# Early source-row gathers started during setup, setup scratch moved to other buffers, and the list-search schedule rearranged

A Trainium2 kernel in raw Bass, reviewed for correctness before it was run.

## The reference

~~~python
import numpy as np
import jax
import jax.numpy as jnp
def _softmax(x, axis=-1):
    return jax.nn.softmax(x, axis=axis)
def _gelu(x):
    return jax.nn.gelu(x, approximate=True)
def _silu(x):
    return jax.nn.silu(x)
def _sigmoid(x):
    return jax.nn.sigmoid(x)
def _layernorm(x, axis=-1, eps=1e-05):
    m = jnp.mean(x, axis=axis, keepdims=True)
    v = jnp.var(x, axis=axis, keepdims=True)
    return (x - m) / jnp.sqrt(v + eps)
def _scatter_add(tgt, idx, src, axis=0):
    return tgt.at[idx].add(src)
def _segment_sum(src, seg, n):
    return jax.ops.segment_sum(src, seg, n)
kernel_name = 'mk_gnn_preln_d4_gnn_r8_1c03f0'
def setup_inputs(seed: int=0):
    np.random.seed(seed)
    _w = jnp.asarray
    def _rec_inputs():
        import jax
        import jax.numpy as jnp
        _gk = jax.random.key(seed)
        x = -0.000202 + 1 * jax.random.normal(jax.random.fold_in(_gk, 1), (12500, 64), jnp.float32)
        src = jax.random.randint(jax.random.fold_in(_gk, 2), (200000,), 0, 12500, jnp.int32)
        dst = jnp.minimum((12500 * jax.random.uniform(jax.random.fold_in(_gk, 3), (200000,)) ** 2.0).astype(jnp.int32), 99999)
        _o = jnp.argsort(dst, stable=True)
        src = src[_o]
        dst = dst[_o]
        edge_attr_32 = -9.77346e-05 + 0.999888 * jax.random.normal(jax.random.fold_in(_gk, 13), (200000, 32), jnp.float32)
        edge_type_16 = jax.random.randint(jax.random.fold_in(_gk, 15), (200000,), 0, 16, jnp.int32)
        return (x, src, dst, edge_attr_32, edge_type_16)
    x, src, dst, edge_attr_32, edge_type_16 = _rec_inputs()
    def _L0_gnn_setup():
        import jax, jax.numpy as jnp
        import numpy as np
        N_NODES = 12500
        N_EDGES = 125000
        IN_FEAT = 64
        OUT_FEAT = 64
        NUM_RELS = 16
        key = jax.random.key(seed)
        ks = jax.random.split(key, 7)
        xavier = np.sqrt(2.0) * np.sqrt(6.0 / (IN_FEAT + OUT_FEAT))
        feat = jax.random.normal(ks[0], (N_NODES, IN_FEAT), dtype=jnp.float32)
        weight = jax.random.uniform(ks[1], (NUM_RELS, IN_FEAT, OUT_FEAT), dtype=jnp.float32, minval=-xavier, maxval=xavier)
        h_bias = jnp.zeros((OUT_FEAT,), dtype=jnp.float32)
        loop_weight = jax.random.uniform(ks[2], (IN_FEAT, OUT_FEAT), dtype=jnp.float32, minval=-xavier, maxval=xavier)
        src = jax.random.randint(ks[3], (N_EDGES,), 0, N_NODES, dtype=jnp.int32)
        dst = jax.random.randint(ks[4], (N_EDGES,), 0, N_NODES, dtype=jnp.int32)
        etype = jax.random.randint(ks[5], (N_EDGES,), 0, NUM_RELS, dtype=jnp.int32)
        return {'feat': feat, 'weight': weight, 'h_bias': h_bias, 'loop_weight': loop_weight, 'src': src, 'dst': dst, 'etype': etype}
    _L0_gnn_all = _L0_gnn_setup()
    _L0_gnn_in = {k: v for k, v in _L0_gnn_all.items() if k in ('weight', 'h_bias', 'loop_weight')}
    del _L0_gnn_all
    def _L1_gnn_setup():
        import jax, jax.numpy as jnp
        import numpy as np
        N_NODES = 12500
        key = jax.random.key(seed)
        k1, k2, k3, k4, k5 = jax.random.split(key, 5)
        feature = jax.random.normal(k1, (N_NODES, 64), dtype=jnp.float32)
        src = jax.random.randint(k2, (200000,), 0, N_NODES, dtype=jnp.int64)
        dst = jax.random.randint(k3, (200000,), 0, N_NODES, dtype=jnp.int64)
        W = jax.random.normal(k4, (64, 128), dtype=jnp.float32) * 0.05
        b = jax.random.normal(k5, (64,), dtype=jnp.float32) * 0.05
        return {'feature': feature, 'src': src, 'dst': dst, 'W': W, 'b': b}
    _L1_gnn_all = _L1_gnn_setup()
    _L1_gnn_in = {k: v for k, v in _L1_gnn_all.items() if k in ('W', 'b')}
    del _L1_gnn_all
    def _L2_gnn_setup():
        import jax, jax.numpy as jnp
        import numpy as np
        N_NODES = 12500
        N_EDGES = 200000
        NODE_F = 64
        EDGE_F = 32
        OUT_F = 64
        HIDDEN = 2 * OUT_F
        IN_F = 2 * NODE_F + EDGE_F
        key = jax.random.key(seed)
        ks = jax.random.split(key, 8)
        nodes = jax.random.normal(ks[0], (N_NODES, NODE_F), dtype=jnp.float32)
        edges = jax.random.normal(ks[1], (N_EDGES, EDGE_F), dtype=jnp.float32)
        senders = jax.random.randint(ks[2], (N_EDGES,), 0, N_NODES, dtype=jnp.int32)
        receivers = jax.random.randint(ks[3], (N_EDGES,), 0, N_NODES, dtype=jnp.int32)
        W1 = jax.random.normal(ks[4], (IN_F, HIDDEN), dtype=jnp.float32) / np.sqrt(IN_F)
        b1 = jnp.zeros((HIDDEN,), dtype=jnp.float32)
        W2 = jax.random.normal(ks[5], (HIDDEN, OUT_F), dtype=jnp.float32) / np.sqrt(HIDDEN)
        b2 = jnp.zeros((OUT_F,), dtype=jnp.float32)
        Wn = jax.random.normal(ks[6], (NODE_F, OUT_F), dtype=jnp.float32) / np.sqrt(NODE_F)
        bn = jnp.zeros((OUT_F,), dtype=jnp.float32)
        return {'nodes': nodes, 'edges': edges, 'senders': senders, 'receivers': receivers, 'W1': W1, 'b1': b1, 'W2': W2, 'b2': b2, 'Wn': Wn, 'bn': bn}
    _L2_gnn_all = _L2_gnn_setup()
    _L2_gnn_in = {k: v for k, v in _L2_gnn_all.items() if k in ('W1', 'b1', 'W2', 'b2', 'Wn', 'bn')}
    del _L2_gnn_all
    def _L3_gnn_setup():
        import jax, jax.numpy as jnp
        import numpy as np
        N = 12500
        E = 200000
        ENC_EDGE = 32
        ENC_NODE = 64
        HIDDEN = 128
        key = jax.random.key(seed)
        ks = jax.random.split(key, 8)
        x = jax.random.normal(ks[0], (N, ENC_NODE), dtype=jnp.float32)
        edge_index = jax.random.randint(ks[1], (2, E), 0, N, dtype=jnp.int64)
        edge_attr = jax.random.normal(ks[2], (E, ENC_EDGE), dtype=jnp.float32)
        u = jax.random.normal(ks[3], (256, ENC_NODE), dtype=jnp.float32)
        batch = jax.random.randint(ks[4], (N,), 0, 256, dtype=jnp.int64)
        in1 = ENC_EDGE + ENC_NODE
        lim1 = float(np.sqrt(6.0 / (in1 + HIDDEN)))
        W1 = jax.random.uniform(ks[5], (in1, HIDDEN), minval=-lim1, maxval=lim1, dtype=jnp.float32)
        b1 = jnp.full((HIDDEN,), 0.01, dtype=jnp.float32)
        in2 = HIDDEN + ENC_NODE
        lim2 = float(np.sqrt(6.0 / (in2 + ENC_NODE)))
        W2 = jax.random.uniform(ks[6], (in2, ENC_NODE), minval=-lim2, maxval=lim2, dtype=jnp.float32)
        b2 = jnp.full((ENC_NODE,), 0.01, dtype=jnp.float32)
        return {'x': x, 'edge_index': edge_index, 'edge_attr': edge_attr, 'u': u, 'batch': batch, 'W1': W1, 'b1': b1, 'W2': W2, 'b2': b2}
    _L3_gnn_all = _L3_gnn_setup()
    _L3_gnn_in = {k: v for k, v in _L3_gnn_all.items() if k in ('u', 'W1', 'b1', 'W2', 'b2')}
    del _L3_gnn_all
    return {'x': x, 'src': src, 'dst': dst, 'edge_attr_32': edge_attr_32, 'edge_type_16': edge_type_16, 'L0_gnn_weight': _L0_gnn_in['weight'], 'L0_gnn_h_bias': _L0_gnn_in['h_bias'], 'L0_gnn_loop_weight': _L0_gnn_in['loop_weight'], 'L1_gnn_W': _L1_gnn_in['W'], 'L1_gnn_b': _L1_gnn_in['b'], 'L2_gnn_W1': _L2_gnn_in['W1'], 'L2_gnn_b1': _L2_gnn_in['b1'], 'L2_gnn_W2': _L2_gnn_in['W2'], 'L2_gnn_b2': _L2_gnn_in['b2'], 'L2_gnn_Wn': _L2_gnn_in['Wn'], 'L2_gnn_bn': _L2_gnn_in['bn'], 'L3_gnn_u': _L3_gnn_in['u'], 'L3_gnn_W1': _L3_gnn_in['W1'], 'L3_gnn_b1': _L3_gnn_in['b1'], 'L3_gnn_W2': _L3_gnn_in['W2'], 'L3_gnn_b2': _L3_gnn_in['b2']}
def reference(x, src, dst, edge_attr_32, edge_type_16, L0_gnn_weight, L0_gnn_h_bias, L0_gnn_loop_weight, L1_gnn_W, L1_gnn_b, L2_gnn_W1, L2_gnn_b1, L2_gnn_W2, L2_gnn_b2, L2_gnn_Wn, L2_gnn_bn, L3_gnn_u, L3_gnn_W1, L3_gnn_b1, L3_gnn_W2, L3_gnn_b2):
    import jax
    import jax.numpy as jnp
    def _L0_gnn_ref(feat, weight, h_bias, loop_weight, src, dst, etype):
        import jax, jax.numpy as jnp
        import numpy as np
        N_NODES = 12500
        N_EDGES = 125000
        IN_FEAT = 64
        OUT_FEAT = 64
        NUM_RELS = 16
        xproj = jnp.einsum('ni,rio->rno', feat, weight)
        m = xproj[etype, src]
        agg = jax.ops.segment_sum(m, dst, num_segments=feat.shape[0])
        return agg + h_bias + feat @ loop_weight
    def _L1_gnn_ref(feature, src, dst, W, b):
        import jax, jax.numpy as jnp
        import numpy as np
        N_NODES = 12500
        agg = jax.ops.segment_sum(feature[src], dst, num_segments=feature.shape[0])
        h = jnp.concatenate([feature, agg], axis=1)
        return h @ W.T + b
    def _L2_gnn_ref(nodes, edges, senders, receivers, W1, b1, W2, b2, Wn, bn):
        import jax, jax.numpy as jnp
        import numpy as np
        N_NODES = 12500
        N_EDGES = 200000
        NODE_F = 64
        EDGE_F = 32
        OUT_F = 64
        HIDDEN = 2 * OUT_F
        IN_F = 2 * NODE_F + EDGE_F
        n_nodes = nodes.shape[0]
        sender_features = nodes[senders]
        receiver_features = nodes[receivers]
        concat = jnp.concatenate([sender_features, receiver_features, edges], axis=-1)
        h = jax.nn.relu(concat @ W1 + b1)
        messages = h @ W2 + b2
        aggregated = jax.ops.segment_sum(messages, receivers, num_segments=n_nodes)
        degree = jax.ops.segment_sum(jnp.ones((receivers.shape[0],), dtype=messages.dtype), receivers, num_segments=n_nodes)
        aggregated = aggregated / jnp.maximum(degree, 1.0)[:, None]
        new_nodes = aggregated + (nodes @ Wn + bn)
        return new_nodes
    def _L3_gnn_ref(x, edge_index, edge_attr, u, batch, W1, b1, W2, b2):
        import jax, jax.numpy as jnp
        import numpy as np
        N = 12500
        E = 200000
        ENC_EDGE = 32
        ENC_NODE = 64
        HIDDEN = 128
        row, col = (edge_index[0], edge_index[1])
        msg = jnp.concatenate([x[row], edge_attr], axis=1)
        msg = msg @ W1 + b1
        agg = jax.ops.segment_sum(msg, col, num_segments=x.shape[0])
        out = jnp.concatenate([x, agg], axis=1)
        return out @ W2 + b2
    edge_index = jnp.stack([src, dst])
    batch0 = jnp.zeros((12500,), jnp.int32)
    h = jnp.maximum(_layernorm(x, axis=-1), 0.0)
    x = x + _L0_gnn_ref(h, L0_gnn_weight, L0_gnn_h_bias, L0_gnn_loop_weight, src, dst, edge_type_16)
    h = jnp.maximum(_layernorm(x, axis=-1), 0.0)
    x = x + _L1_gnn_ref(h, src, dst, L1_gnn_W, L1_gnn_b)
    h = jnp.maximum(_layernorm(x, axis=-1), 0.0)
    x = x + _L2_gnn_ref(h, edge_attr_32, src, dst, L2_gnn_W1, L2_gnn_b1, L2_gnn_W2, L2_gnn_b2, L2_gnn_Wn, L2_gnn_bn)
    h = jnp.maximum(_layernorm(x, axis=-1), 0.0)
    x = x + _L3_gnn_ref(h, edge_index, edge_attr_32, L3_gnn_u, batch0, L3_gnn_W1, L3_gnn_b1, L3_gnn_W2, L3_gnn_b2)
    return x
_drawn_inputs = setup_inputs
def setup_inputs(seed=0):
    import zlib
    import numpy as np
    out = dict(_drawn_inputs(seed))
    spreads = {'L0_gnn_h_bias': (0.0, 0.1),
     'L2_gnn_b1': (0.0, 0.567),
     'L2_gnn_b2': (0.0, 0.316),
     'L2_gnn_bn': (0.0, 0.292),
     'L3_gnn_b1': (0.009999999776482582, 0.6),
     'L3_gnn_b2': (0.009999999776482582, 0.6)}
    factors = {'L1_gnn_b': 4.8}
    for name, (base, spread) in spreads.items():
        noise = np.random.default_rng([zlib.crc32(name.encode()), seed]).standard_normal(out[name].shape)
        drawn = base * np.exp(spread * noise) if base else spread * noise
        out[name] = jnp.asarray(drawn.astype(out[name].dtype))
    for name, factor in factors.items():
        out[name] = (out[name] * factor).astype(out[name].dtype)
    return out
~~~

## The kernel before

This version passed the check below.

Parts that the change does not touch are left out, as marked.

~~~python
from contextlib import ExitStack
import concourse.bass as bass
from concourse import mybir
F32 = mybir.dt.float32
BF16 = mybir.dt.bfloat16
I32 = mybir.dt.int32
ALU = mybir.AluOpType
ACT = mybir.ActivationFunctionType
AX = mybir.AxisListType
DVE_ENGINE = mybir.EngineType.DVE
SP_ENGINE = mybir.EngineType.SP
ACT_ENGINE = mybir.EngineType.Activation
PE_ENGINE = mybir.EngineType.PE
P = 128
D = 64
FE = 32
H = 128
RELS = 16
DEG = D + FE
N = 12500
E = 200000
KW = 7
BLK = P * KW
NB = -(-N // BLK)
NPAD = NB * BLK
ACC_W = NPAD + P
PAIRS = NB // 2
TILES = 4
GE = P * TILES
PER = 8
SLOTS = 4
ITERS = -(-E // (GE * PER))
G = ITERS * PER
CH = -(-G // P)
PAD_DST = -1000000.0
MAX_PASSES = -(-N // P)
EPS = 1e-5
F16 = mybir.dt.float16
F8 = mybir.dt.float8e4
PANEL_STRIPS = (
# ... lines 41 to 58 left out
TAIL_STRIPS = 4 * ((126, 4 * (((7, 1, 18),),)),) + ((112, 3 * (((7, 1, 16),),)),)
TAIL_NODE = 7880
DENSE_1 = 312
DENSE_3 = 352
DENSE_EDGES = DENSE_1 * GE
TAIL_EDGES = (DENSE_3 - DENSE_1) * GE
DENSE_CH = -(-DENSE_3 // P)
HI = NPAD // P
CUTS = 2
HALF_ROWS = 50
UNIT_COLS = 10
WIDEST = 7
STRIP_COLS = 128
HOT_END = HI * WIDEST
HOT_W = HOT_END + (2 * HALF_ROWS - HI) * WIDEST
ROW_STEP = 16
SRC_BITS = 14
SPARE_ROWS = 32
GAP = SPARE_ROWS * ROW_STEP
TABLE_ROWS = (DENSE_EDGES + GAP + TAIL_EDGES) // ROW_STEP + SPARE_ROWS
PACKED = (TABLE_ROWS - 1) * ROW_STEP + P
NO_NODE = 1 << 16
BLOCK_ENDS = (107, 151, 184, 212, 237, 259, 279, 298, 316, 333, 349, 364, 379)
COUNT_MAX = 15.5
EARLY, EARLY_NODES = 24, 64
HIGH = 4096.0
def lay_out():
    panels, strips, frames, runs, node, tile, at, gap = [], [], [], [], 0, 0, 0, 0
    for n, (cols, shapes) in enumerate(PANEL_STRIPS + TAIL_STRIPS):
        if n == len(PANEL_STRIPS):
            node, gap = TAIL_NODE, -tile % P
        panels.append((cols, len(shapes), node, at))
        for shape in shapes:
            begin, col = len(frames), 0
            for width, tiles, count in shape:
                assert width <= WIDEST
                if runs and runs[-1][1:3] == (width, tiles) and n != len(PANEL_STRIPS):
                    runs[-1] = runs[-1][:3] + (runs[-1][3] + count, runs[-1][4])
# ... lines 97 to 105 left out
PANELS, STRIPS, FRAMES, RUNS, COUNT_TILES, TABLE, LIST_GAP = lay_out()
HEAD_PANELS = len(PANEL_STRIPS)
HEAD_TILES = FRAMES[STRIPS[sum(len(shapes) for _, shapes in PANEL_STRIPS)][2]][3]
HEAD_CH = (HEAD_TILES + LIST_GAP) // P
LISTED = COUNT_TILES + LIST_GAP
# ... lines 111 to 121 left out
UNITS, STRIP_UNITS = make_units()
TILE_WIDTH = [width for width, tiles, _, _ in FRAMES for _ in range(tiles)]
UNIT_TILES = [held[-1][3] + held[-1][1] for _, held in UNITS]
QUADS = [range(t, min(t + TILES, HEAD_TILES)) for t in range(0, HEAD_TILES, TILES)]
QUADS += [range(t, min(t + TILES, COUNT_TILES)) for t in range(HEAD_TILES, COUNT_TILES, TILES)]
QUAD_OF = [k for k, tiles in enumerate(QUADS) for _ in tiles]
LIST_CH = -(-LISTED // P)
CHECKED = STRIP_UNITS[0]
DONE_BLOCKS = 10
SEQUENCES = {1: list(range(HEAD_PANELS))[::-1], 3: list(range(len(PANELS)))[::-1]}
SPANS = ((29, 8), (72, 16), (116, 24), (164, 32), (201, 40), (242, 48), (290, 56), (335, 64), (380, 72), (384, 80),
# ... lines 133 to 136 left out
def gnn_program(nc, x, src, dst, edge_attr, edge_type, w_rel, b_rel, w_loop, w_sum, b_sum,
                w1_mlp, b1_mlp, w2_mlp, b2_mlp, wn_mlp, bn_mlp, w1_lin, b1_lin, w2_lin, b2_lin, out):
    rel_table = nc.dram_tensor("rel_table", [NPAD * RELS, D], F32).ap()
    h1_table = nc.dram_tensor("h1_table", [NPAD, 2 * D], F16).ap()
    snd_table = nc.dram_tensor("snd_table", [NPAD, H], F32).ap()
    rcv_table = nc.dram_tensor("rcv_table", [ACC_W, H], F32).ap()
    h3_table = nc.dram_tensor("h3_table", [NPAD, 2 * D], F16).ap()
    pair1_table = nc.dram_tensor("pair1_table", [NB, P, KW * 2 * D], F16).ap()
    pair3_table = nc.dram_tensor("pair3_table", [NB, P, KW * 2 * D], F16).ap()
    counts = nc.dram_tensor("counts", [TABLE], F8).ap()
    packed = nc.dram_tensor("packed", [PACKED], I32).ap()
    list_table = nc.dram_tensor("list_table", [TABLE_ROWS, P], I32).ap()
    with ExitStack() as ctx:
        def sb(name, shape, dt=F32, scope=ctx):
            return scope.enter_context(nc.sbuf_tensor(name, shape, dt))
        held = []
        def sem(name):
            held.append(nc.alloc_semaphore(name=name))
# ... lines 155 to 200 left out
        table_stored = nc.alloc_semaphore(name="table_stored")
        lists_in = nc.alloc_semaphore(name="lists_in")
        early_in = nc.alloc_semaphore(name="early_in")
# ... lines 204 to 220 left out
def setup(nc, sem, env):
# ... lines 222 to 233 left out
    LOADS = 23
# ... lines 235 to 242 left out
    search_ready = sem("setup_search_ready")
    rows_turned = sem("setup_rows_turned")
    ready_made = sem("setup_ready_made")
    turned = sem("setup_turned")
    evacuated = sem("setup_evacuated")
    schedule_made = sem("setup_schedule_made")
    with ExitStack() as scope:
        def sb(name, shape, dt=F32):
            return scope.enter_context(nc.sbuf_tensor(name, shape, dt))
        raw_dst = sb("raw_dst", [P, CH, GE], I32)
        raw_src = sb("raw_src", [P, CH, GE], I32)
        raw_typ = sb("raw_typ", [P, CH, GE], I32)
        dst_f, src_f, inside = [env["early_room"][:, t * CH * GE:(t + 1) * CH * GE].rearrange("p (c e) -> p c e", c=CH)
                                for t in range(3)]
        row_f = sb("row_f", [P, CH, GE])
        off_f = sb("off_f", [P, CH, GE])
        key_f = sb("key_f", [P, 1, GE])
        typ_f = sb("typ_f", [P, 1, GE])
        late = sb("late", [P, 1])
        first = sb("first", [P, CH])
        base_f = sb("base_f", [P, CH])
        in_span = sb("in_span", [P, 2])
        all_in = sb("all_in", [P, 1])
        low_end, high_end = ACC_W - DENSE_CH * GE - 3 * LIST_CH * P, ACC_W - DENSE_CH * GE
        packed_i = acc[:, high_end:ACC_W].bitcast(I32).rearrange("p (c e) -> p c e", c=DENSE_CH)
        pad_i = sb("pad_i", [1, PACKED - DENSE_EDGES - GAP - TAIL_EDGES], I32)
        tile_rows = acc[0:1, low_end:high_end].rearrange("a (t c) -> a t c", t=3)
        first_wide = acc[:, 0:DENSE_CH * P].rearrange("p (c m) -> p c m", c=DENSE_CH)
        tile_cols = acc[0:3 * LIST_CH, DENSE_CH * P:(DENSE_CH + 1) * P]
        group_of = sb("group_of", [P, CH])
        span = sb("span", [P, CH])
        lowest = sb("lowest", [P, CH])
        last_f = sb("last_f", [P, 1])
        ones = sb("ones", [P, P])
        part = sb("part", [P, 1])
        w_sum_raw = sb("w_sum_raw", [D, 2 * D])
        w0 = sb("w0", [P, D + RELS * D])
        base_wide = sb("base_wide", [P, CH, NB])
        block_end = sb("block_end", [P, 1])
        iteration = acc[0:NB, (DENSE_CH + 1) * P:(DENSE_CH + 1) * P + G]
        ready = sb("ready", [NB, 1])
        turn_ps = [scope.enter_context(nc.psum_tensor(f"turn_ps{i}", [P, 512], F32)) for i in range(4)]
        row_ps = scope.enter_context(nc.psum_tensor("row_ps", [P, 512], F32))
        sum_ps = scope.enter_context(nc.psum_tensor("sum_ps", [P, 512], F32))
        w_ps = scope.enter_context(nc.psum_tensor("w_ps", [P, 512], F32))
        search_ps = scope.enter_context(nc.psum_tensor("search_ps", [P, 512], F32))
        full_rows = E // (P * GE) * P * GE
        tail_rows = (E - full_rows) // GE
        tail_edges = E - full_rows - tail_rows * GE
        full_windows = N // P
        tail_nodes = N - full_windows * P
        idx_src, idx_rel, rel_dst = env["idx_src"], env["idx_rel"], env["rel_dst"]
        count_iota, control, ordered, masked = (env["count_iota"], env["control"], env["ordered"],
# ... lines 296 to 304 left out
        with nc.Block() as block:
            @block.gpsimd
            def _(pool):
                nc.gpsimd.memset(raw_dst[:, CH - 1, :], int(PAD_DST)).then_inc(zeroed, 1)
                nc.gpsimd.memset(raw_src[:, CH - 1, :], 0).then_inc(zeroed, 1)
                nc.gpsimd.memset(raw_typ[:, CH - 1, :], 0).then_inc(zeroed, 1)
                nc.gpsimd.memset(xs[:, NB - 1, :], 0.0).then_inc(zeroed, 1)
                nc.gpsimd.memset(w_edge[:, :], 0.0).then_inc(zeroed, 1)
                nc.gpsimd.memset(wc2[:, :], 0.0).then_inc(zeroed, 1)
                nc.gpsimd.memset(wp1[:, :], 0.0).then_inc(zeroed, 1)
                nc.gpsimd.iota(iota[:, :], [[1, P]], base=0, channel_multiplier=0,
                               allow_small_or_imprecise_dtypes=True).then_inc(const_ready, 1)
# ... lines 317 to 320 left out
                nc.gpsimd.iota(iteration[:, :].rearrange("b (i g) -> b i g", g=PER), [[1, ITERS], [0, PER]],
                               base=1, channel_multiplier=0,
                               allow_small_or_imprecise_dtypes=True).then_inc(const_ready, 1)
                nc.gpsimd.memset(ones[:, :], 1.0).then_inc(const_ready, 1)
                nc.gpsimd.iota(group_of[:, :], [[P, CH]], base=0, channel_multiplier=1,
                               allow_small_or_imprecise_dtypes=True).then_inc(const_ready, 1)
                nc.gpsimd.iota(count_iota[:, :], [[1, HI * WIDEST]], base=0, channel_multiplier=0,
                               allow_small_or_imprecise_dtypes=True).then_inc(const_ready, 1)
                nc.gpsimd.memset(pad_i[:, :], NO_NODE << SRC_BITS).then_inc(rows_made, 1)
                for unused in (slice(HEAD_TILES, HEAD_CH * P), slice(LISTED, LIST_CH * P)):
                    nc.gpsimd.memset(tile_rows[:, 0, unused], float(NPAD)).then_inc(rows_made, 1)
                    nc.gpsimd.memset(tile_rows[:, 1:3, unused], 0.0).then_inc(rows_made, 1)
                for node, width, tiles, count, tile in RUNS:
                    to = slice(tile, tile + tiles * count)
                    nc.gpsimd.iota(tile_rows[:, 0, to].rearrange("a (f t) -> a f t", t=tiles),
                                   [[width, count], [0, tiles]], base=node, channel_multiplier=0,
                                   allow_small_or_imprecise_dtypes=True).then_inc(rows_made, 1)
                    nc.gpsimd.memset(tile_rows[:, 1, to], float(width)).then_inc(rows_made, 1)
                    if tiles == 1:
                        nc.gpsimd.memset(tile_rows[:, 2, to], 0.0).then_inc(rows_made, 1)
                    else:
                        nc.gpsimd.iota(tile_rows[:, 2, to].rearrange("a (f t) -> a f t", t=tiles),
                                       [[0, count], [P // ROW_STEP, tiles]], base=0, channel_multiplier=0,
                                       allow_small_or_imprecise_dtypes=True).then_inc(rows_made, 1)
            @block.sync
            def _(sp):
                edge_lists = ((raw_dst, dst), (raw_src, src), (raw_typ, edge_type))
                for raw, edges in edge_lists:
                    sp.dma_start(raw[:, 0:CH - 1, :],
                                 edges[0:full_rows].rearrange("(c g e) -> g c e", g=P, e=GE)
                                 ).then_inc(edges_loaded, 16)
                sp.wait_ge(zeroed, 3)
                for raw, edges in edge_lists:
                    sp.dma_start(raw[0:tail_rows, CH - 1, :],
                                 edges[full_rows:full_rows + tail_rows * GE].rearrange("(g e) -> g e", e=GE)
                                 ).then_inc(edges_loaded, 16)
                    sp.dma_start(raw[tail_rows:tail_rows + 1, CH - 1, 0:tail_edges],
# ... lines 358 to 395 left out
                sp.dma_start(packed[0:whole * GE].rearrange("(c g e) -> g c e", g=P, e=GE),
                             packed_i[:, 0:DENSE_CH - 1, :]).then_inc(packed_stored, 16)
                sp.dma_start(packed[whole * GE:DENSE_EDGES].rearrange("(g e) -> g e", e=GE),
                             packed_i[0:DENSE_1 - whole, DENSE_CH - 1, :]).then_inc(packed_stored, 16)
                tail = DENSE_EDGES + GAP
                sp.dma_start(packed[DENSE_EDGES:tail].rearrange("(a e) -> a e", a=1),
                             pad_i[:, 0:GAP]).then_inc(packed_stored, 16)
                sp.dma_start(packed[tail:tail + TAIL_EDGES].rearrange("(g e) -> g e", e=GE),
                             packed_i[DENSE_1 - whole:DENSE_3 - whole, DENSE_CH - 1, :]).then_inc(packed_stored, 16)
                sp.dma_start(packed[tail + TAIL_EDGES:PACKED].rearrange("(a e) -> a e", a=1),
                             pad_i[:, :]).then_inc(packed_stored, 16)
# ... lines 407 to 413 left out
            def _(dve):
# ... lines 415 to 449 left out
                link(nc.vector.scalar_tensor_tensor(out=first[:, :], in0=dst_f[:, :, 0], scalar=0.0,
                                                    in1=base_f[:, :], op0=ALU.max, op1=ALU.add))
                link(nc.vector.tensor_copy(first_wide[:, :, :],
                                           first[:, 0:DENSE_CH].unsqueeze(2).to_broadcast([P, DENSE_CH, P])))
                dve.sem_inc(firsts_ready, 1)
                def spread(t):
                    return t[:, :].unsqueeze(2).to_broadcast([P, CH, GE])
                link(nc.vector.tensor_tensor(off_f[:, :, :], dst_f[:, :, :], spread(first), ALU.subtract))
                dve.wait_ge(lists_ready, 3)
                nc.vector.scalar_tensor_tensor(out=row_f[:, :, :], in0=src_f[:, :, :], scalar=float(RELS),
                                               in1=row_f[:, :, :], op0=ALU.mult,
                                               op1=ALU.add).then_inc(lists_ready, 1)
                link(nc.vector.tensor_tensor(inside[:, :, :], off_f[:, :, :], spread(span), ALU.is_lt))
                link(nc.vector.scalar_tensor_tensor(out=inside[:, :, :], in0=off_f[:, :, :], scalar=0.0,
                                                    in1=inside[:, :, :], op0=ALU.is_ge, op1=ALU.mult))
                link(nc.vector.tensor_reduce(in_span[:, 0:1], inside[:, :, :], AX.XY, ALU.add))
                link(nc.vector.tensor_tensor(lowest[:, :], first[:, :], lowest[:, :], ALU.is_lt))
                link(nc.vector.tensor_scalar(late[:, :], group_of[:, 0:1], float(EARLY), None, ALU.is_lt))
                link(nc.vector.scalar_tensor_tensor(out=late[:, :], in0=first[:, 0:1],
                                                    scalar=float(EARLY_NODES - P // RELS), in1=late[:, :],
                                                    op0=ALU.is_gt, op1=ALU.mult))
                link(nc.vector.tensor_tensor(lowest[:, 0:1], lowest[:, 0:1], late[:, :], ALU.max))
                link(nc.vector.tensor_reduce(in_span[:, 1:2], lowest[:, :], AX.X, ALU.max))
                dve.sem_inc(span_ready, 1)
                dve.wait_ge(span_summed, 1)
# ... lines 475 to 502 left out
                link(nc.vector.tensor_copy(first_row[:, :], search_ps[:, 0:DENSE_3]))
                dve.wait_ge(turned, len(lists) + 1)
                link(nc.vector.tensor_copy(base_row[:, :], row_ps[0:1, 0:CH * P]))
                nc.vector.tensor_scalar(ordered_row[:, :], row_ps[0:1, 0:CH * P], spare[0:1, 0:1], None, ALU.add)
# ... lines 507 to 509 left out
                link(nc.vector.scalar_tensor_tensor(out=iteration[:, :], in0=row_ps[0:NB, 0:G],
                                                    scalar=block_end[0:NB, 0:1], in1=iteration[:, :],
                                                    op0=ALU.is_lt, op1=ALU.mult))
                nc.vector.tensor_reduce(ready[:, :], iteration[:, :], AX.X, ALU.max).then_inc(ready_made, 1)
                dve.wait_ge(turned, len(lists) + 3)
                nc.vector.tensor_copy(wc1[0:D, :], w_ps[0:D, 0:D])
                nc.vector.tensor_scalar(wp1[0:D, 0:D], w_ps[0:D, D:2 * D], 1.0 / HIGH, None, ALU.mult)
                nc.vector.tensor_scalar(wp3a[0:D, :], wp3a[0:D, :], 1.0 / HIGH, None, ALU.mult)
                nc.vector.memset(wp1[DEG:DEG + 1, D:D + 1], 1.0)
                nc.vector.memset(schedule[:, 0:1], 0)
                dve.wait_ge(turned, len(lists) + 4)
                nc.vector.tensor_copy(schedule[:, 1:NB + 1], sum_ps[0:1, 64:64 + NB]).then_inc(schedule_made, 1)
                dve.wait_ge(schedule_made, 1)
                make_control(nc, link, control[0], fast, masked[0], last_f, passes_f, schedule)
            @block.tensor
            def _(pe):
# ... lines 526 to 535 left out
                for n, (to, laid, c) in enumerate(lists):
                    if n >= 4:
                        pe.wait_ge(evacuated, n - 3)
                    if c == 0:
                        if to is idx_src:
# ... lines 541 to 551 left out
                    for u in range(TILES):
                        last = nc.tensor.transpose(turn_ps[n % 4][:, u * P:(u + 1) * P], view[:, u, :], ident[:, :])
                    last.then_inc(turned, 1)
                turn_rows()
                for c in range(CH):
                    last = nc.tensor.matmul(row_ps[0:NB, c * P:(c + 1) * P], base_wide[:, c, :], ident[:, :],
                                            start=True, stop=True)
                last.then_inc(turned, 1)
                pe.wait_ge(loaded, 16 * LOADS)
                for half in range(2):
                    nc.tensor.transpose(w_ps[0:D, half * D:(half + 1) * D],
                                        w_sum_raw[:, half * D:(half + 1) * D],
                                        ident[0:D, 0:D]).then_inc(turned, 1)
                pe.wait_ge(ready_made, 1)
                nc.tensor.matmul(sum_ps[0:1, 64:64 + NB], ready[:, :], ident[0:NB, 0:NB], start=True,
                                 stop=True).then_inc(turned, 1)
            @block.scalar
            def _(act):
                act.wait_ge(edges_loaded, 9 * 16)
                nc.scalar.copy(dst_f[:, :, :], raw_dst[:, :, :]).then_inc(dst_ready, 1)
                nc.scalar.copy(src_f[:, :, :], raw_src[:, :, :]).then_inc(lists_ready, 1)
                nc.scalar.copy(row_f[:, :, :], raw_typ[:, :, :]).then_inc(lists_ready, 1)
                nc.scalar.copy(typ_f[:, :, :], raw_typ[:, 0:1, :]).then_inc(lists_ready, 1)
                for n, (to, _, c) in enumerate(lists):
                    act.wait_ge(turned, n + 1)
                    turned_lists = turn_ps[n % 4][:, :].rearrange("p (u g) -> p u g", u=TILES)
                    groups = EARLY if to is rel_key else min(P, G - c * P)
                    if c == 0 and to is not rel_key:
                        nc.scalar.activation(
                            to[:, G * TILES:(G + PER) * TILES].rearrange("p (g u) -> p u g", u=TILES),
                            turned_lists[:, :, 0:PER], ACT.Copy,
                            bias=float(-P) if to is rel_dst else 0.0)
                    nc.scalar.copy(
                        to[:, c * GE:c * GE + groups * TILES].rearrange("p (g u) -> p u g", u=TILES),
                        turned_lists[:, :, 0:groups]).then_inc(evacuated, 1)
def make_control(nc, link, control, ordered, masked, last_f, passes_f, schedule):
    link(nc.vector.tensor_scalar(masked[:, :], ordered[:, :], -1.0, 4.0e6, ALU.add, ALU.mult))
    link(nc.vector.tensor_scalar(last_f[:, :], ordered[:, :], float(1 - ITERS), float(ITERS), ALU.mult,
                                 ALU.add))
    link(nc.vector.tensor_copy(control["last"][:, :], last_f[0:1, :]))
    link(nc.vector.tensor_scalar(control["last_block"][:, :], ordered[0:1, :], float(1 - NB), float(NB),
                                 ALU.mult, ALU.add))
    link(nc.vector.tensor_scalar(control["outs"][:, :], ordered[0:1, :], float(1 - NB), float(NB - 1),
                                 ALU.mult, ALU.add))
    link(nc.vector.tensor_scalar(control["first"][:, :], ordered[0:1, :], float(ITERS - 1), None, ALU.mult))
    link(nc.vector.tensor_scalar(control["first_block"][:, :], ordered[0:1, :], float(NB - 1), None, ALU.mult))
    link(nc.vector.tensor_tensor(control["runs"][:, :], last_f[0:1, :], passes_f[:, :], ALU.mult))
    link(nc.vector.tensor_scalar(control["schedule"][:, :], schedule[:, :], last_f[0:1, 0:1], None, ALU.min))
def first_nodes(nc, sem, xs, w0_parts, table, ident, env):
# ... lines 601 to 608 left out
    own_ready = sem("first_own_ready")
    own_added = sem("first_own_added")
    rows_ready = sem("first_rows_ready")
    rows_copied = sem("first_rows_copied")
    stored = [sem(f"first_stored{k}") for k in range(KW)]
    search_step = sem("first_search_step")
    groups_found = sem("first_groups_found")
    places_found = sem("first_places_found")
    acc, dst, list_table = env["acc"], env["dst"], env["list_table"]
    list_cols, list_group, frame_key = env["list_cols"], env["list_group"], env["frame_key"]
    first_row = env["first_row"]
    table_stored, lists_in = env["table_stored"], env["lists_in"]
    SEARCH, SEARCH_FROM = 3, 3
    SEARCHES = [range(c, min(c + SEARCH, LIST_CH)) for c in range(0, LIST_CH, SEARCH)]
    groups_in = [sem(f"first_groups_in{i}") for i in range(len(SEARCHES))]
    AHEAD = 28
    STEPS = 9
    NORM_STEPS = 8
    with ExitStack() as scope:
        def sb(n, shape, dt=F32):
            return scope.enter_context(nc.sbuf_tensor("first_" + n, shape, dt))
        def ps(n, shape):
            return scope.enter_context(nc.psum_tensor("first_" + n, shape, F32))
        mean = sb("mean", [P, KW])
        rstd = sb("rstd", [P, KW])
        xc = sb("xc", [P, KW, D])
        sq = sb("sq", [P, KW, D])
        h = [sb(f"h{i}", [P, KW, D]) for i in range(2)]
# ... lines 637 to 649 left out
        with nc.Block() as block:
            @block.tensor
            def _(pe):
# ... lines 653 to 655 left out
                def turn(b, s):
# ... lines 657 to 659 left out
                    for k in range(KW):
                        last = nc.tensor.transpose(ht_ps[0:D, k * P:(k + 1) * P], h[s][:, k, :], ident[:, :])
                    last.then_inc(turned, 1)
                def products(b, s, more):
                    def project(to, k, c0, c1):
# ... lines 665 to 689 left out
            def _(act):
# ... lines 691 to 694 left out
                def first_part(b, s):
                    act.wait_ge(rows_ready, (b + 1) * KW)
                    act.wait_ge(turned, b + 3)
                    nc.scalar.activation(ht[s][0:D, :], ht_ps[0:D, 0:BLK], ACT.Copy, scale=HIGH
                                         ).then_inc(high_ready, 1)
# ... lines 700 to 707 left out
                        act.wait_ge(stored[k], 16 * b + 16)
                        nc.scalar.copy(rows[k][:, :], row_ps[slot][:, :]).then_inc(rows_copied, 1)
                root(0)
                first_part(0, 0)
                with act.Fori(0, PAIRS - 1) as q:
                    for s in range(2):
                        copy_rows(q * 2 + s, s, True)
                copy_rows(NB - 2, 0, True)
                copy_rows(NB - 1, 1, False)
            @block.gpsimd
            def _(pool):
                lists = frame_key[:, :].bitcast(I32).rearrange("p (c e) -> p c e", c=LIST_CH)
                x, idx_src, early_x = env["x"], env["idx_src"], env["early_x"]
                def gather_x(tiles):
                    for t in tiles:
                        nc.gpsimd.indirect_dma_start(
                            early_x[:, t // TILES, t % TILES, :], None, x,
                            bass.IndirectOffsetOnAxis(ap=idx_src[:, t:t + 1], axis=0)).then_inc(env["early_in"], 16)
                gather_x(range(AHEAD))
                pool.wait_ge(groups_found, 1)
                of = dst[0:E // GE * GE].rearrange("(g e) -> g e", e=GE)
                for c in range(LIST_CH):
                    nc.gpsimd.indirect_dma_start(
                        group_rows[:, c, :], None, of,
                        bass.IndirectOffsetOnAxis(ap=group_i[:, c:c + 1], axis=0)
                    ).then_inc(groups_in[c // SEARCH], 16)
                gather_x(range(AHEAD, EARLY * TILES))
                pool.wait_ge(places_found, 1)
                pool.wait_ge(table_stored, 16)
                for c in range(LIST_CH):
                    nc.gpsimd.indirect_dma_start(
                        lists[:, c, :], None, list_table,
                        bass.IndirectOffsetOnAxis(ap=place_i[:, c:c + 1], axis=0)).then_inc(lists_in, 16)
            @block.vector
            def _(dve):
                dve.sem_inc(own_added, 1)
                dve.sem_inc(low_ready, 1)
                def linker(at):
                    done = [0]
# ... lines 747 to 751 left out
                def normalise(b, s, at):
# ... lines 753 to 757 left out
                    link(nc.vector.reciprocal(rstd[:, :], rstd[:, :]))
                    dve.wait_ge(turned, b + 1)
                    link(nc.vector.scalar_tensor_tensor(
                        out=h[s][:, :, :], in0=xc[:, :, :], scalar=0.0,
# ... lines 762 to 779 left out
                def find_groups(half):
# ... lines 781 to 786 left out
                    if half == 1:
# ... lines 788 to 796 left out
                        nc.vector.tensor_copy(group_i[:, :], list_group[:, :]).then_inc(groups_found, 1)
                def search(of):
                    at = slice(of[0], of[-1] + 1)
                    dve.wait_ge(groups_in[of[0] // SEARCH], 16 * len(of))
                    found(nc.vector.tensor_tensor(
                        room[:, 0:len(of), :], group_rows[:, at, :],
# ... lines 803 to 814 left out
                                            ALU.add).then_inc(places_found, 1)
                normalise(0, 0, 0)
                split(0, 0, NORM_STEPS)
                normalise(1, 1, STEPS)
                begin = STEPS + NORM_STEPS
                for b in range(NB - 2):
                    s = b % 2
                    split(b + 1, 1 - s, begin + b * STEPS)
                    add_own(b)
                    normalise(b + 2, s, begin + b * STEPS + STEPS - NORM_STEPS)
                    if b < 2:
                        find_groups(b)
                    if SEARCH_FROM <= b < SEARCH_FROM + len(SEARCHES):
                        search(SEARCHES[b - SEARCH_FROM])
                    if b == SEARCH_FROM + len(SEARCHES):
                        find_places()
                split(NB - 1, 1, begin + (NB - 2) * STEPS)
                add_own(NB - 2)
                add_own(NB - 1)
            @block.sync
            def _(sp):
                to = table.rearrange("(b k p r) f -> b k p (r f)", p=P, k=KW, r=RELS)
                for k in range(KW):
                    sp.sem_inc(stored[k], 16)
                with sp.Fori(0, NB) as b:
                    for k in range(KW):
                        sp.wait_ge(rows_copied, b * KW + k + 3)
# ... lines 842 to 853 left out
def layer_phase(nc, sem, layer, env):
# ... lines 855 to 876 left out
    DENSE = {1: DENSE_1, 3: DENSE_3}.get(layer, 0)
    FIRST = EARLY // PER if build else DENSE // PER
    NIT = ITERS - 1 - FIRST
    NG = NIT * PER
    PIECES, PIECE = (4, 25) if layer == 1 else (2, 2 * KW)
    ROW0 = 0 if layer == 1 else DONE_BLOCKS * KW
    SEQUENCE = SEQUENCES.get(layer, [])
    STEPS = PIECES * CUTS * len(SEQUENCE) if dense else NG
    PARTS = 11
    PART_STEPS = (((0,), (), (1, 2)) if final else
                  ((0,), (), (1, 2, 3, 4), (), (5, 6), (7, 8), (9, 10)) if dense else
                  tuple((part,) for part in range(PARTS)))
    SPREAD = STEPS - 2 * PIECES * CUTS if layer == 1 else STEPS
# ... lines 890 to 912 left out
    LAST_STEP = max(list(parts_at) + [STEPS]) + 1
# ... lines 914 to 923 left out
    UNIT_RING, PAIR_RING = 3, 3
# ... lines 925 to 983 left out
    SLOT_PER, SLOT, DONE = 1, 1 + PER - SLOTS, 1 + PER
# ... lines 985 to 1009 left out
    with ExitStack() as scope:
        def sb(n, shape, dt=F32):
            return scope.enter_context(nc.sbuf_tensor(name + n, shape, dt))
        def ps(n, shape=(P, 512), dt=F32):
            return scope.enter_context(nc.psum_tensor(name + n, list(shape), dt))
# ... lines 1015 to 1064 left out
        if build:
            HOT, STAGES = 3, 2
# ... lines 1067 to 1084 left out
            CHUNKS = [range(c, min(c + TILES, LIST_CH)) for c in range(0, LIST_CH, TILES)]
            CHUNK_EVERY, BEGIN, END = 2, EARLY + 14, NG - 4
            CHUNK_FROM = EARLY + 3
# ... lines 1088 to 1104 left out
            EARLY_STEPS = 7
# ... lines 1106 to 1126 left out
        if dense:
            RING = 3
# ... lines 1129 to 1175 left out
        with nc.Block() as block:
            @block.gpsimd
            def _(pool):
                of = table[0] if mlp else table
                def gather_group(q):
                    g, group = q % PER, FIRST * PER + q
                    padding = group * GE >= E
                    pool.wait_ge(summed, q + SLOT_PER)
                    for u in range(1 if padding else TILES):
                        at = group * TILES + u
# ... lines 1186 to 1189 left out
                def gather_slot(n, r, g):
                    pool.wait_ge(idx_in[g], r * 16 + 16)
                    pool.wait_ge(summed, n * PER + g + SLOT_PER)
                    pool.sem_inc(gather_begun, 1)
                    for u in range(TILES):
# ... lines 1195 to 1206 left out
            def _(sp):
# ... lines 1208 to 1210 left out
                def load_idx(i, g):
                    sp.dma_start(idx_slot[g][:, :],
                                 idx[:, bass.ds((i * PER + g) * TILES, TILES)]).then_inc(idx_in[g], 16)
                def load_attr(n, i, g, base):
                    j = g % SLOTS
# ... lines 1216 to 1239 left out
                    if mlp:
                        sp.wait_ge(pre_ready, n * PER + g + 1)
                        sp.dma_start(rcv[j][:, :],
                                     table[1][bass.ds(base, P), :]).then_inc(rcv_in[g], 16)
                def load_attr_group(q):
                    g, group = q % PER, FIRST * PER + q
# ... lines 1246 to 1257 left out
                def store_strip(k):
                    cols, at, _, _ = STRIPS[k]
                    sp.wait_ge(evacuated, STRIP_UNITS[k])
                    sp.dma_start(counts[at:at + P * HI * cols].rearrange("(p w) -> p w", p=P),
                                 strip[k % STAGES][:, 0:HI * cols]).then_inc(counts_stored[k % STAGES], 16)
# ... lines 1263 to 1360 left out
            def _(act):
# ... lines 1362 to 1402 left out
                def take_keys(m):
# ... lines 1404 to 1408 left out
                    act.wait_ge(keys_turned, 2 * m + 2)
                    nc.scalar.copy(frame_key[:, at], unit_ps[m % 2][:, 512:512 + len(of) * P]).then_inc(keys_out, 1)
                def evacuate(u):
                    k, held = UNITS[u]
# ... lines 1413 to 1422 left out
                    nc.scalar.copy(to[:, :, col:col + w].rearrange("p (v h) c -> p v h c", v=2),
                                   of.rearrange("p v (h c) -> p v h c", c=w), saturate=False).then_inc(evacuated, 1)
                def edges(n, p, i):
                    if layer == 0:
# ... lines 1427 to 1433 left out
                def node_part(part, b, m):
                    if part == 0:
                        act.wait_ge(block_final, m + 1)
                        at = bass.ds(b * BLK, BLK)
                        nc.scalar.copy(stage[0:stage_rows, :], acc[0:stage_rows, at]).then_inc(staged, 1)
                    if part == 1 and final:
                        act.wait_ge(x_posted, m + 1)
# ... lines 1441 to 1460 left out
                    if part in (6, 8):
                        t = (part - 6) // 2
                        w0, cols = halves[t][0] * P, len(halves[t]) * P
                        act.wait_ge(turned, m * 2 + t + 1)
                        nc.scalar.copy(ht[0:D, w0:w0 + cols], ht_ps[0:D, 0:cols]).then_inc(ht_ready, 1)
                    if part == 8 and paired:
# ... lines 1467 to 1551 left out
            def _(dve):
# ... lines 1553 to 1576 left out
                else:
                    nc.vector.memset(acc[0:sums, :], 0.0).then_inc(cleared, 1)
                dve.sem_inc(acc_added, 2)
                if mlp:
# ... lines 1581 to 1624 left out
                def make_early(e):
# ... lines 1626 to 1630 left out
                    if e == 0:
                        dve.wait_ge(env["early_in"], 16 * EARLY * TILES)
                    norm_steps(nc, link, early_x[:, e, :, :], early_mean[:, :], early_rstd[:, :], early_xc, early_sq)
                    dve.sem_inc(early_var, 1)
# ... lines 1635 to 2195 left out
_INS = ["x", "src", "dst", "edge_attr_32", "edge_type_16", "L0_gnn_weight", "L0_gnn_h_bias",
        "L0_gnn_loop_weight", "L1_gnn_W", "L1_gnn_b", "L2_gnn_W1", "L2_gnn_b1", "L2_gnn_W2", "L2_gnn_b2",
        "L2_gnn_Wn", "L2_gnn_bn", "L3_gnn_W1", "L3_gnn_b1", "L3_gnn_W2", "L3_gnn_b2"]
def kernel(**inputs):
# ... lines 2200 to 2205 left out
    for name in _INS:
        a = _np.ascontiguousarray(inputs[name])
        arrays[f"in_{name}_dram"] = a
        args.append(nc.dram_tensor(f"in_{name}_dram", a.shape, _mybir.dt.from_np(a.dtype),
                                   kind="ExternalInput").ap())
    out = nc.dram_tensor("out_0_dram", (N, D), _mybir.dt.float32, kind="ExternalOutput").ap()
# ... lines 2212 to 2215 left out
~~~

## The change

The change starts the first 14 gathers of early `x` rows inside `setup`, as soon as the first chunk of source indices is on chip, so the Pool queue does useful work before `first_nodes`. To free `early_room` for those rows, `dst_f` moves into `frame_key`, while `src_f` and `inside` share a free stretch of `acc`. The share of gathers issued ahead of the list lookups rises from 28 to 42. The group searches are spread over blocks 4 to 8, and the places are found one block earlier.

~~~diff
--- before.py
+++ after.py
@@ -80,8 +80,9 @@
 NO_NODE = 1 << 16
 BLOCK_ENDS = (107, 151, 184, 212, 237, 259, 279, 298, 316, 333, 349, 364, 379)
 COUNT_MAX = 15.5
 EARLY, EARLY_NODES = 24, 64
+SETUP_TILES = 14
 HIGH = 4096.0
 def lay_out():
     panels, strips, frames, runs, node, tile, at, gap = [], [], [], [], 0, 0, 0, 0
     for n, (cols, shapes) in enumerate(PANEL_STRIPS + TAIL_STRIPS):
@@ -251,10 +252,9 @@
             return scope.enter_context(nc.sbuf_tensor(name, shape, dt))
         raw_dst = sb("raw_dst", [P, CH, GE], I32)
         raw_src = sb("raw_src", [P, CH, GE], I32)
         raw_typ = sb("raw_typ", [P, CH, GE], I32)
-        dst_f, src_f, inside = [env["early_room"][:, t * CH * GE:(t + 1) * CH * GE].rearrange("p (c e) -> p c e", c=CH)
-                                for t in range(3)]
+        dst_f = env["frame_key"][:, 0:CH * GE].rearrange("p (c e) -> p c e", c=CH)
         row_f = sb("row_f", [P, CH, GE])
         off_f = sb("off_f", [P, CH, GE])
         key_f = sb("key_f", [P, 1, GE])
         typ_f = sb("typ_f", [P, 1, GE])
@@ -279,8 +279,10 @@
         w0 = sb("w0", [P, D + RELS * D])
         base_wide = sb("base_wide", [P, CH, NB])
         block_end = sb("block_end", [P, 1])
         iteration = acc[0:NB, (DENSE_CH + 1) * P:(DENSE_CH + 1) * P + G]
+        src_f = inside = acc[:, (DENSE_CH + 1) * P + G:(DENSE_CH + 1) * P + G + CH * GE].rearrange("p (c e) -> p c e", c=CH)
+        assert (DENSE_CH + 1) * P + G + CH * GE <= low_end
         ready = sb("ready", [NB, 1])
         turn_ps = [scope.enter_context(nc.psum_tensor(f"turn_ps{i}", [P, 512], F32)) for i in range(4)]
         row_ps = scope.enter_context(nc.psum_tensor("row_ps", [P, 512], F32))
         sum_ps = scope.enter_context(nc.psum_tensor("sum_ps", [P, 512], F32))
@@ -341,8 +343,10 @@
                     else:
                         nc.gpsimd.iota(tile_rows[:, 2, to].rearrange("a (f t) -> a f t", t=tiles),
                                        [[0, count], [P // ROW_STEP, tiles]], base=0, channel_multiplier=0,
                                        allow_small_or_imprecise_dtypes=True).then_inc(rows_made, 1)
+                pool.wait_ge(evacuated, 1)
+                gather_x(nc, env, range(SETUP_TILES))
             @block.sync
             def _(sp):
                 edge_lists = ((raw_dst, dst), (raw_src, src), (raw_typ, edge_type))
                 for raw, edges in edge_lists:
@@ -458,8 +462,9 @@
                 dve.wait_ge(lists_ready, 3)
                 nc.vector.scalar_tensor_tensor(out=row_f[:, :, :], in0=src_f[:, :, :], scalar=float(RELS),
                                                in1=row_f[:, :, :], op0=ALU.mult,
                                                op1=ALU.add).then_inc(lists_ready, 1)
+                dve.wait_ge(turned, CH)
                 link(nc.vector.tensor_tensor(inside[:, :, :], off_f[:, :, :], spread(span), ALU.is_lt))
                 link(nc.vector.scalar_tensor_tensor(out=inside[:, :, :], in0=off_f[:, :, :], scalar=0.0,
                                                     in1=inside[:, :, :], op0=ALU.is_ge, op1=ALU.mult))
                 link(nc.vector.tensor_reduce(in_span[:, 0:1], inside[:, :, :], AX.XY, ALU.add))
@@ -583,8 +588,13 @@
                             bias=float(-P) if to is rel_dst else 0.0)
                     nc.scalar.copy(
                         to[:, c * GE:c * GE + groups * TILES].rearrange("p (g u) -> p u g", u=TILES),
                         turned_lists[:, :, 0:groups]).then_inc(evacuated, 1)
+def gather_x(nc, env, tiles):
+    for t in tiles:
+        nc.gpsimd.indirect_dma_start(
+            env["early_x"][:, t // TILES, t % TILES, :], None, env["x"],
+            bass.IndirectOffsetOnAxis(ap=env["idx_src"][:, t:t + 1], axis=0)).then_inc(env["early_in"], 16)
 def make_control(nc, link, control, ordered, masked, last_f, passes_f, schedule):
     link(nc.vector.tensor_scalar(masked[:, :], ordered[:, :], -1.0, 4.0e6, ALU.add, ALU.mult))
     link(nc.vector.tensor_scalar(last_f[:, :], ordered[:, :], float(1 - ITERS), float(ITERS), ALU.mult,
                                  ALU.add))
@@ -617,12 +627,13 @@
     acc, dst, list_table = env["acc"], env["dst"], env["list_table"]
     list_cols, list_group, frame_key = env["list_cols"], env["list_group"], env["frame_key"]
     first_row = env["first_row"]
     table_stored, lists_in = env["table_stored"], env["lists_in"]
-    SEARCH, SEARCH_FROM = 3, 3
+    SEARCH = 3
     SEARCHES = [range(c, min(c + SEARCH, LIST_CH)) for c in range(0, LIST_CH, SEARCH)]
     groups_in = [sem(f"first_groups_in{i}") for i in range(len(SEARCHES))]
-    AHEAD = 28
+    AHEAD = 42
+    SEARCH_AT = {4: (0,), 5: (1,), 6: (2, 3), 7: (4,), 8: (5, 6)}
     STEPS = 9
     NORM_STEPS = 8
     with ExitStack() as scope:
         def sb(n, shape, dt=F32):
@@ -716,23 +727,17 @@
                 copy_rows(NB - 1, 1, False)
             @block.gpsimd
             def _(pool):
                 lists = frame_key[:, :].bitcast(I32).rearrange("p (c e) -> p c e", c=LIST_CH)
-                x, idx_src, early_x = env["x"], env["idx_src"], env["early_x"]
-                def gather_x(tiles):
-                    for t in tiles:
-                        nc.gpsimd.indirect_dma_start(
-                            early_x[:, t // TILES, t % TILES, :], None, x,
-                            bass.IndirectOffsetOnAxis(ap=idx_src[:, t:t + 1], axis=0)).then_inc(env["early_in"], 16)
-                gather_x(range(AHEAD))
+                gather_x(nc, env, range(SETUP_TILES, AHEAD))
                 pool.wait_ge(groups_found, 1)
                 of = dst[0:E // GE * GE].rearrange("(g e) -> g e", e=GE)
                 for c in range(LIST_CH):
                     nc.gpsimd.indirect_dma_start(
                         group_rows[:, c, :], None, of,
                         bass.IndirectOffsetOnAxis(ap=group_i[:, c:c + 1], axis=0)
                     ).then_inc(groups_in[c // SEARCH], 16)
-                gather_x(range(AHEAD, EARLY * TILES))
+                gather_x(nc, env, range(AHEAD, EARLY * TILES))
                 pool.wait_ge(places_found, 1)
                 pool.wait_ge(table_stored, 16)
                 for c in range(LIST_CH):
                     nc.gpsimd.indirect_dma_start(
@@ -823,11 +828,11 @@
                     add_own(b)
                     normalise(b + 2, s, begin + b * STEPS + STEPS - NORM_STEPS)
                     if b < 2:
                         find_groups(b)
-                    if SEARCH_FROM <= b < SEARCH_FROM + len(SEARCHES):
-                        search(SEARCHES[b - SEARCH_FROM])
-                    if b == SEARCH_FROM + len(SEARCHES):
+                    for n in SEARCH_AT.get(b, ()):
+                        search(SEARCHES[n])
+                    if b == 1 + max(SEARCH_AT):
                         find_places()
                 split(NB - 1, 1, begin + (NB - 2) * STEPS)
                 add_own(NB - 2)
                 add_own(NB - 1)
~~~

## The check

The check is the build for the chip, then a run in the instruction-level simulator with its race detector on. The run must end, and the outputs must be finite and agree with the reference within bounds. The ways it can end:

A. it passes
B. a data race: two accesses to the same memory (SBUF, PSUM or DRAM) that nothing orders, a PSUM bank conflict among them
C. a semaphore race: a wait that different increments can meet, or an increment or clear that is not ordered with a wait and can change what the wait sees
D. deadlock or hang: instructions wait on each other for ever, whether the build finds the cycle, the simulator stops, or the run times out
E. NaN or inf turns up in an output or on the way
F. wrong values: finite, but they differ from the reference by more than the check allows
G. a read of memory that was never written or still holds another tile's data, or an access out of bounds
H. the build refuses the kernel: no space, an operand or instruction that the hardware rules do not allow, or a check of the builder such as low-precision accumulation
I. the chip stops the program with an error

## The review, before the run

**Sharing of `src_f` and `inside` (most risk).** ACT writes `src_f`. It is then read by the DVE op that builds `row_f` and by PE's transposes for the `idx_src` lists. DVE later overwrites the same bytes as `inside`.
- PE against DVE is ordered by the new `dve.wait_ge(turned, CH)`. PE increments `turned` once per list, on the last transpose. With CH = 4 the wait covers all source chunks only if the four `idx_src` lists come first.
- The definition of `lists` is not shown. The `if c == 0:` / `if to is idx_src:` structure suggests targets outside and chunks inside, and `pool.wait_ge(evacuated, 1)` assumes the same order.
- The `row_f` op is not linked, so its read of `src_f` may be ordered before the `inside` write only by DVE program order. It is a read followed by a write on one in-order engine. If PE's source wait is on the fourth `lists_ready`, a semaphore chain orders it too.

**Possible cycle.** DVE now waits for PE before it reaches `dve.sem_inc(span_ready, 1)`.
- Lists 0 to 3 need no `evacuated` wait, because that starts at `n >= 4`. DVE makes the `row_f` op's `lists_ready` increment and `firsts_ready` before it blocks.
- A cycle exists if PE waits on `span_ready` before the source lists. Those PE lines are hidden. DVE raises `lists_ready` ahead of the span work, which suggests that PE starts the lists first.

**Space in `acc`.** `iteration` ends at 4·128 + 392 = 904, so the shared view is 904:2952. The searches are numbered 0 to 6 in threes, so LIST_CH is 19 to 21. `low_end` is 12672 − 1536 − 384·LIST_CH, which is at least 3072. The assert holds. `first_wide` (0:384), `tile_cols` (384:512), `tile_rows` and `packed_i` are disjoint from the view.

**`dst_f` in `frame_key`.** The bitcast to I32 and the 128-wide list rows make `frame_key` LIST_CH·128 four-byte words, at least 2432 against 2048 needed. Its next shown writer is the list gather, after the setup block and `places_found`.

**Early gathers.** `early_room` held three 2048-column views. `early_x` needs 24·4·64 = 6144 columns, the same total, and all three views have moved out. The gathers read `idx_src[:, 0:14]`. List 0 writes columns 0:512 and its copy carries `evacuated`, so the wait covers the indices. Later chunks write other columns.

**Counts.** 14 + 28 + 54 = 96 gathers give 1536 increments, equal to `16 * EARLY * TILES`. `early_in` is allocated outside the per-phase list, like `table_stored`, so its count may cross the phase boundary. `evacuated` has one incrementing engine, ACT, and its two waiters, PE and Pool, only read it.

**Search schedule.** Searches 0 to 6 each run once, in order, in blocks 4 to 8. `find_places` runs at block 9, inside `range(NB - 2)` = 0..11. Each search waits for its own `groups_in`, and Pool needs nothing later than `groups_found` to issue those gathers. Two searches in one block reuse `room` through the same `found` chain.

**Initialisation and numerics.** `src_f` is written over all 128·4·512 elements from a fully filled `raw_src`. The arithmetic is unchanged. `packed_i` appears to come from the raw integer lists. If it used `src_f` after the overwrite, the values would be wrong, but `src_f` is the converted copy and the raw arrays remain available.

**Build.** No SBUF or PSUM is added. `low_end` is defined before the assert. `gather_x` is module level and resolves at call time.

The place that deserves the least trust is the reuse of `src_f` as `inside` behind `dve.wait_ge(turned, CH)`, both for the list order and for the unlinked `row_f` read. The visible code supports it.

Chances: A 0.69, B 0.13, C 0.01, D 0.08, E 0.01, F 0.04, G 0.02, H 0.01, I 0.01.

Forecast: A

## The result

The version failed with a data race.

~~~text
RaceCondition: Single-core race (core 0)
WRITE(acc) without proper synchronization with prior op READ(acc) which is DVE instruction #34, but this WRITE is only synchronized with DVE instructions through #33.
Prior Instruction I-295 : DVE TensorScalarPtr wait:S[setup_lists_ready]>=3 out=[dt.float32@row_f_set:[[2048, 128], [1, 2048]]] in=[dt.float32@acc_set+904:[[12672, 128], [1, 2048]], 16, dt.float32@row_f_set:[[2048, 128], [1, 2048]]] op0=AluOpType.mult reverse0=False op1=AluOpType.add reverse1=False apply_transpose=False is_tensor_scalar_addr=False is_scalar_tensor_tensor=True is_tensor_tensor_scan=False negate_second_output=False  update:S[setup_lists_ready]++1
Current Instruction I-297 : DVE TensorTensor wait:S[setup_turned]>=4 out=[dt.float32@acc_set+904:[[12672, 128], [1, 2048]]] in=[dt.float32@off_f_set:[[2048, 128], [1, 2048]], dt.float32@span_set:[[4, 128], [1, 4], [0, 512]]] op=AluOpType.is_lt  update:S[setup_chain]++1
~~~

## The repair

A later version passed the same check. Against the failing version:

~~~diff
--- before.py
+++ after.py
@@ -458,18 +458,19 @@
                 dve.sem_inc(firsts_ready, 1)
                 def spread(t):
                     return t[:, :].unsqueeze(2).to_broadcast([P, CH, GE])
                 link(nc.vector.tensor_tensor(off_f[:, :, :], dst_f[:, :, :], spread(first), ALU.subtract))
                 dve.wait_ge(lists_ready, 3)
                 nc.vector.scalar_tensor_tensor(out=row_f[:, :, :], in0=src_f[:, :, :], scalar=float(RELS),
                                                in1=row_f[:, :, :], op0=ALU.mult,
                                                op1=ALU.add).then_inc(lists_ready, 1)
                 dve.wait_ge(turned, CH)
+                dve.wait_ge(lists_ready, 4)
                 link(nc.vector.tensor_tensor(inside[:, :, :], off_f[:, :, :], spread(span), ALU.is_lt))
                 link(nc.vector.scalar_tensor_tensor(out=inside[:, :, :], in0=off_f[:, :, :], scalar=0.0,
                                                     in1=inside[:, :, :], op0=ALU.is_ge, op1=ALU.mult))
                 link(nc.vector.tensor_reduce(in_span[:, 0:1], inside[:, :, :], AX.XY, ALU.add))
                 link(nc.vector.tensor_tensor(lowest[:, :], first[:, :], lowest[:, :], ALU.is_lt))
                 link(nc.vector.tensor_scalar(late[:, :], group_of[:, 0:1], float(EARLY), None, ALU.is_lt))
                 link(nc.vector.scalar_tensor_tensor(out=late[:, :], in0=first[:, 0:1],
                                                     scalar=float(EARLY_NODES - P // RELS), in1=late[:, :],
                                                     op0=ALU.is_gt, op1=ALU.mult))
~~~

## Why

The fault comes from giving two names to one buffer. The change writes `src_f = inside = acc[:, (DENSE_CH + 1) * P + G:...]`. Before it, `src_f` and `inside` were separate thirds of `early_room`, so an operation that read one could not collide with an operation that wrote the other.

Two Vector instructions now meet on those bytes:

1. I-295 is the `scalar_tensor_tensor` that builds `row_f`. It reads `in0=src_f[:, :, :]`, printed as `acc_set+904` with 2048 columns. It is not wrapped in `link`; its completion goes to `.then_inc(lists_ready, 1)`.
2. I-297 is the `tensor_tensor` with `ALU.is_lt`. It writes `inside[:, :, :]`, the same `acc_set+904` and the same 2048 columns.

The change added one wait for the new sharing, `dve.wait_ge(turned, CH)`. The message prints it as `wait:S[setup_turned]>=4`. That wait covers the other reader of `src_f`, the transposes on PE. It does not cover the reader on the Vector engine itself.

The `link` chain does not cover it either. I-297 carries `update:S[setup_chain]++1`, while I-295 carries only `update:S[setup_lists_ready]++1`. No linked operation stands between the two, so no chain count reached before I-297 can report that I-295 is done. In the code the linked `off_f` operation comes directly before the `row_f` operation. This fits the wording that the write is synchronized "through #33" while the read is #34.

A path through PE could have closed the gap, had the first four `turned` increments depended on the fourth `lists_ready`. The checker's verdict shows that they carried no such order.

The repair adds one line, `dve.wait_ge(lists_ready, 4)`. ACT raises `lists_ready` three times, for `src_f`, `row_f` and `typ_f`, and I-295 already waits for those three. Its own completion is the fourth in the code shown. The Vector queue therefore stops until the `row_f` operation has finished reading `src_f`, and only then overwrites the bytes as `inside`.

This is a real ordering by completion and does not merely silence the check. It cannot hang, because I-295 stands earlier in the same queue and needs nothing from after the new wait. The later write of `inside` goes through `link` behind the first, so it is covered too.

`dve.wait_ge(turned, CH)` stays and is the line that orders PE's reads before the write. The repair leaves the early gathers, `SETUP_TILES`, the move of `dst_f`, `AHEAD` and `SEARCH_AT` as they were, and the check passes, so none of them caused the failure.

The evidence does not show I-296, the body of `link`, or, apart from `pe.wait_ge(evacuated, n - 3)`, the waits that PE makes before its list transposes. The identity of #33 is read from the code order, not printed.

## On a chip

Harm on a chip is not shown: both instructions walk the same 2048 columns in the same order on one engine, and the reader is issued first. The new wait on four rounds of PE work sits between them in the queue, but nothing orders those rounds after the read, so they may already be done and the wait may add no delay. The Trainium skill's page on VectorE measures stale data only for a read after a write on the same engine without a semaphore; it gives no measurement for a write after a read by an earlier instruction. Whether the overwrite is harmless was not run.

## The review in hindsight

The review found the right pair of instructions and named the reuse of `src_f` as `inside` as the place deserving least trust, "both for the list order and for the unlinked `row_f` read". It then closed the suspicion too early and gave B only 0.13.

The step that went wrong is: "It is a read followed by a write on one in-order engine." It assumed that issue order counts as ordering. The next sentence, "If PE's source wait is on the fourth `lists_ready`", offered a chain through PE but left it as a condition. For the `row_f` read, the conclusion "The visible code supports it" then rested on nothing firm.

The shown code speaks against trusting program order. Nearly every dependent Vector operation goes through `link`. The engine also waits on its own increment elsewhere: `.then_inc(schedule_made, 1)` is followed by `dve.wait_ge(schedule_made, 1)`. The `row_f` operation sends its completion to `lists_ready` alone, and the Vector waits on `lists_ready` shown in that stretch stop at `dve.wait_ge(lists_ready, 3)`. Following that one increment to its waiters would have shown that no Vector wait near the write receives it.

The arithmetic for the view, 904:2952, was right, and so was reading the new `turned` wait as the cover for PE.

## What to carry to other kernels

When a change lets two names share one buffer, list every reader of the old contents, including those on the engine that will write the new ones. For each reader, name the semaphore that its completion raises and the wait before the write that receives it. An operation that increments a different semaphore from its neighbours is not covered by their chain until a linked operation issued after it has been waited for, and here the race detector did not accept program order on the Vector engine in its place.
